# Factored graph-attention kernel: reworked loads, prefetch, source-term broadcast, buffer sharing and the adjacency guard

A Trainium2 kernel in Tile, reviewed for correctness before it was run.

## The reference

~~~python
import numpy as np
import jax
import jax.numpy as jnp
def _softmax(x, axis=-1):
    return jax.nn.softmax(x, axis=axis)
def _gelu(x):
    return jax.nn.gelu(x, approximate=True)
def _silu(x):
    return jax.nn.silu(x)
def _sigmoid(x):
    return jax.nn.sigmoid(x)
def _layernorm(x, axis=-1, eps=1e-5):
    m = jnp.mean(x, axis=axis, keepdims=True)
    v = jnp.var(x, axis=axis, keepdims=True)
    return (x - m) / jnp.sqrt(v + eps)
def _scatter_add(tgt, idx, src, axis=0):
    return tgt.at[idx].add(src)
def _segment_sum(src, seg, n):
    return jax.ops.segment_sum(src, seg, n)
kernel_name = 'mk_adj_preln_d4_adj_256_40b308'
def setup_inputs(seed: int = 0):
    np.random.seed(seed)
    _w = jnp.asarray
    def _rec_inputs():
        import jax
        import jax.numpy as jnp
        _gk = jax.random.key(seed)
        x = -0.0002928 + 1 * jax.random.normal(jax.random.fold_in(_gk, 1), (16, 1024, 256), jnp.float32)
        _a = jax.random.bernoulli(jax.random.fold_in(_gk, 2), 0.015625, (16, 1024, 1024))
        _a = jnp.logical_or(_a, jnp.swapaxes(_a, -1, -2))
        _a = jnp.logical_or(_a, jnp.eye(1024, dtype=bool))
        adj = _a.astype(jnp.int32)
        return x, adj
    x, adj = _rec_inputs()
    def _L0_gnn_setup():
        import jax, jax.numpy as jnp
        import numpy as np
        key = jax.random.key(seed)
        k1, k2, k3, k4 = jax.random.split(key, 4)
        B, N, F, U = (8, 2048, 256, 256)
        x = jax.random.normal(k1, (B, N, F), dtype=jnp.float32)
        adj = jax.random.randint(k2, (B, N, N), 0, 2, dtype=jnp.int32)
        W_msg = jax.random.normal(k3, (F, U), dtype=jnp.float32) / np.sqrt(F)
        W_upd = jax.random.normal(k4, (F, U), dtype=jnp.float32) / np.sqrt(F)
        bias = jnp.zeros((U,), dtype=jnp.float32)
        return {'x': x, 'adj': adj, 'W_msg': W_msg, 'W_upd': W_upd, 'bias': bias}
    _L0_gnn_all = _L0_gnn_setup()
    _L0_gnn_in = {k: v for k, v in _L0_gnn_all.items() if k in ('W_msg', 'W_upd', 'bias', )}
    del _L0_gnn_all
    def _L1_gnn_setup():
        import jax, jax.numpy as jnp
        import numpy as np
        B, N, D = (8, 1024, 256)
        H, HO = (4, 64)
        T = 5
        NEG = -1000000000.0
        EPS = 1e-06
        key = jax.random.key(seed)
        ks = jax.random.split(key, 6)
        nodes_embed = jax.random.normal(ks[0], (B, N, D), dtype=jnp.float32)
        node_adj = jax.random.randint(ks[1], (B, N, N), 0, T + 1)
        W = jax.random.normal(ks[2], (H, D, HO), dtype=jnp.float32) * (1.0 / np.sqrt(D))
        a_src = jax.random.normal(ks[3], (H, T, HO), dtype=jnp.float32) * 0.1
        a_dst = jax.random.normal(ks[4], (H, T, HO), dtype=jnp.float32) * 0.1
        bias = jnp.zeros((H, HO), dtype=jnp.float32)
        ln_gamma = jnp.ones((H, HO), dtype=jnp.float32)
        ln_beta = jnp.zeros((H, HO), dtype=jnp.float32)
        return {'nodes_embed': nodes_embed, 'node_adj': node_adj, 'W': W, 'a_src': a_src, 'a_dst': a_dst, 'bias': bias, 'ln_gamma': ln_gamma, 'ln_beta': ln_beta}
    _L1_gnn_all = _L1_gnn_setup()
    _L1_gnn_in = {k: v for k, v in _L1_gnn_all.items() if k in ('W', 'a_src', 'a_dst', 'bias', 'ln_gamma', 'ln_beta', )}
    del _L1_gnn_all
    def _L2_gnn_setup():
        import jax, jax.numpy as jnp
        import numpy as np
        NEG_INF = -1000000000.0
        LRELU_ALPHA = 0.2
        key = jax.random.key(seed)
        k1, k2, k3, k4, k5 = jax.random.split(key, 5)
        B, N, Din, H, F = (8, 1024, 256, 4, 64)
        X = jax.random.normal(k1, (B, N, Din), dtype=jnp.float32)
        A = jax.random.randint(k2, (B, N, N), 0, 2).astype(jnp.int32)
        W = jax.random.normal(k3, (Din, H * F), dtype=jnp.float32) * np.sqrt(2.0 / (Din + H * F))
        a_src = jax.random.normal(k4, (H, F), dtype=jnp.float32) * np.sqrt(2.0 / (1 + F))
        a_dst = jax.random.normal(k5, (H, F), dtype=jnp.float32) * np.sqrt(2.0 / (1 + F))
        return {'X': X, 'A': A, 'W': W, 'a_src': a_src, 'a_dst': a_dst}
    _L2_gnn_all = _L2_gnn_setup()
    _L2_gnn_in = {k: v for k, v in _L2_gnn_all.items() if k in ('W', 'a_src', 'a_dst', )}
    del _L2_gnn_all
    def _L3_gnn_setup():
        import jax, jax.numpy as jnp
        import numpy as np
        NEG_INF = -1000000000.0
        LEAKY_SLOPE = 0.2
        key = jax.random.key(seed)
        k1, k2, k3, k4 = jax.random.split(key, 4)
        B, N, D_in, D_out = (8, 2048, 256, 256)
        x = jax.random.normal(k1, (B, N, D_in), dtype=jnp.float32)
        adj_matrix = jax.random.randint(k2, (B, N, N), 0, 2, dtype=jnp.int32)
        W = jax.random.normal(k3, (D_out, D_in), dtype=jnp.float32) / np.sqrt(D_in)
        a = jax.random.normal(k4, (1, 2 * D_out), dtype=jnp.float32) / np.sqrt(2 * D_out)
        return {'x': x, 'adj_matrix': adj_matrix, 'W': W, 'a': a}
    _L3_gnn_all = _L3_gnn_setup()
    _L3_gnn_in = {k: v for k, v in _L3_gnn_all.items() if k in ('W', 'a', )}
    del _L3_gnn_all
    return {
        "x": x,
        "adj": adj,
        "L0_gnn_W_msg": _L0_gnn_in["W_msg"],
        "L0_gnn_W_upd": _L0_gnn_in["W_upd"],
        "L0_gnn_bias": _L0_gnn_in["bias"],
        "L1_gnn_W": _L1_gnn_in["W"],
        "L1_gnn_a_src": _L1_gnn_in["a_src"],
        "L1_gnn_a_dst": _L1_gnn_in["a_dst"],
        "L1_gnn_bias": _L1_gnn_in["bias"],
        "L1_gnn_ln_gamma": _L1_gnn_in["ln_gamma"],
        "L1_gnn_ln_beta": _L1_gnn_in["ln_beta"],
        "L2_gnn_W": _L2_gnn_in["W"],
        "L2_gnn_a_src": _L2_gnn_in["a_src"],
        "L2_gnn_a_dst": _L2_gnn_in["a_dst"],
        "L3_gnn_W": _L3_gnn_in["W"],
        "L3_gnn_a": _L3_gnn_in["a"],
    }
def reference(x, adj, L0_gnn_W_msg, L0_gnn_W_upd, L0_gnn_bias, L1_gnn_W, L1_gnn_a_src, L1_gnn_a_dst, L1_gnn_bias, L1_gnn_ln_gamma, L1_gnn_ln_beta, L2_gnn_W, L2_gnn_a_src, L2_gnn_a_dst, L3_gnn_W, L3_gnn_a):
    import jax
    import jax.numpy as jnp
    def _L0_gnn_ref(x, adj, W_msg, W_upd, bias):
        import jax, jax.numpy as jnp
        import numpy as np
        a = adj.astype(x.dtype)
        h = jnp.einsum('bnf,fu->bnu', x, W_msg)
        msg_sum = jnp.einsum('bij,biu->bju', a, h)
        deg = jnp.sum(a, axis=1)
        messages = jnp.where(deg[..., None] > 0, msg_sum / jnp.maximum(deg, 1.0)[..., None], 0.0)
        out = jnp.einsum('bnf,fu->bnu', x, W_upd) + messages + bias
        return jax.nn.relu(out)
    def _L1_gnn_ref(nodes_embed, node_adj, W, a_src, a_dst, bias, ln_gamma, ln_beta):
        import jax, jax.numpy as jnp
        import numpy as np
        B, N, D = (8, 1024, 256)
        H, HO = (4, 64)
        T = 5
        NEG = -1000000000.0
        EPS = 1e-06
        h = jnp.einsum('bnd,hde->bhne', nodes_embed, W)
        e_src = jnp.einsum('bhne,hte->bhtn', h, a_src)
        e_dst = jnp.einsum('bhne,hte->bhtn', h, a_dst)
        n_types = a_src.shape[1]
        weight = jnp.zeros(h.shape[:2] + (h.shape[2], h.shape[2]), dtype=h.dtype)
        for t in range(n_types):
            mask = (node_adj == t + 1).astype(h.dtype)[:, None]
            weight = weight + mask * (e_src[:, :, t, :, None] + e_dst[:, :, t, None, :])
        weight = jax.nn.leaky_relu(weight, negative_slope=0.01)
        weight = jnp.where(node_adj[:, None] == 0, NEG, weight)
        attention = jax.nn.softmax(weight, axis=-1)
        dst = jnp.einsum('bhij,bhje->bhie', attention, h) + bias[None, :, None, :]
        out = jax.nn.relu(dst) + h
        mu = out.mean(axis=-1, keepdims=True)
        var = out.var(axis=-1, keepdims=True)
        out = (out - mu) / jnp.sqrt(var + EPS) * ln_gamma[None, :, None, :] + ln_beta[None, :, None, :]
        b, hh, n, e = out.shape
        return out.transpose(0, 2, 1, 3).reshape(b, n, hh * e)
    def _L2_gnn_ref(X, A, W, a_src, a_dst):
        import jax, jax.numpy as jnp
        import numpy as np
        NEG_INF = -1000000000.0
        LRELU_ALPHA = 0.2
        B, N, _ = X.shape
        H, F = a_src.shape
        Wh = (X @ W).reshape(B, N, H, F)
        e_src = jnp.einsum('bnhf,hf->bnh', Wh, a_src)
        e_dst = jnp.einsum('bjhf,hf->bjh', Wh, a_dst)
        e = jax.nn.leaky_relu(e_src[:, :, None, :] + e_dst[:, None, :, :], LRELU_ALPHA)
        mask = (A > 0)[..., None]
        e = jnp.where(mask, e, NEG_INF)
        alpha = jax.nn.softmax(e, axis=2)
        Hout = jnp.einsum('bijh,bjhf->bihf', alpha, Wh)
        Hout = jax.nn.elu(Hout)
        return Hout.reshape(B, N, H * F)
    def _L3_gnn_ref(x, adj_matrix, W, a):
        import jax, jax.numpy as jnp
        import numpy as np
        NEG_INF = -1000000000.0
        LEAKY_SLOPE = 0.2
        h = jnp.einsum('bnd,od->bno', x, W)
        D = h.shape[-1]
        a_left, a_right = (a[0, :D], a[0, D:])
        e = (h @ a_left)[:, :, None] + (h @ a_right)[:, None, :]
        e = jnp.where(e > 0, e, LEAKY_SLOPE * e)
        e = jnp.where(adj_matrix == 0, NEG_INF, e)
        alpha = jax.nn.softmax(e, axis=-1)
        return jnp.einsum('bij,bjd->bid', alpha, h)
    h = jnp.maximum(_layernorm(x, axis=-1), 0.0)
    x = x + _L0_gnn_ref(h, adj, L0_gnn_W_msg, L0_gnn_W_upd, L0_gnn_bias)
    h = jnp.maximum(_layernorm(x, axis=-1), 0.0)
    x = x + _L1_gnn_ref(h, adj, L1_gnn_W, L1_gnn_a_src, L1_gnn_a_dst, L1_gnn_bias, L1_gnn_ln_gamma, L1_gnn_ln_beta)
    h = jnp.maximum(_layernorm(x, axis=-1), 0.0)
    x = x + _L2_gnn_ref(h, adj, L2_gnn_W, L2_gnn_a_src, L2_gnn_a_dst)
    h = jnp.maximum(_layernorm(x, axis=-1), 0.0)
    x = x + _L3_gnn_ref(h, adj, L3_gnn_W, L3_gnn_a)
    return x
~~~

## The kernel before

This version passed the check below.

Parts that the change does not touch are left out, as marked.

~~~python
from contextlib import ExitStack
import concourse.bass as bass
import concourse.tile as tile
from concourse import mybir
from concourse.masks import make_identity
from concourse._compat import with_exitstack
F32 = mybir.dt.float32
F32R = mybir.dt.float32r
BF16 = mybir.dt.bfloat16
I32 = mybir.dt.int32
U8 = mybir.dt.uint8
AF = mybir.ActivationFunctionType
ALU = mybir.AluOpType
AX = mybir.AxisListType
PSUM = bass.MemoryType.PSUM
P = 128
LN_EPS = 1e-5
HEAD_LN_EPS = 1e-6
NEG = -1e30
TERM_MAX = 30.0
PB = 4
P3B = 8
LAG = 75.0
@with_exitstack
def tile_general(
    ctx: ExitStack,
    tc: tile.TileContext,
    x: bass.AP,
    adj: bass.AP,
    w_msg: bass.AP,
    w_upd: bass.AP,
# ... lines 32 to 44 left out
):
    nc = tc.nc
    B, N, D = x.shape
    H, _, E = w1.shape
    T = a_src1.shape[1]
    NB = N // P
    KC = D // P
    NH = N // 512
    HP = H // 2
    NS1 = H * T
    WCOLS = D + NS1
    const = ctx.enter_context(tc.tile_pool(name="const", bufs=1))
    graph = ctx.enter_context(tc.tile_pool(name="graph", bufs=2))
    work = ctx.enter_context(tc.tile_pool(name="work", bufs=2))
    small = ctx.enter_context(tc.tile_pool(name="small", bufs=4))
    ps_e = ctx.enter_context(tc.tile_pool(name="ps_e", bufs=2, space=PSUM))
    ps_t = ctx.enter_context(tc.tile_pool(name="ps_t", bufs=2, space=PSUM))
    ps_a = ctx.enter_context(tc.tile_pool(name="ps_a", bufs=2, space=PSUM))
    def load_x(b):
        t = graph.tile([P, NB, D], F32, tag="x", name="x_t", bufs=1)
        nc.sync.dma_start(t, x[bass.ds(b, 1)].rearrange("o (n p) f -> p (o n) f", p=P))
        return t
    def load_adj(b, ib):
        t = graph.tile([P, N], I32, tag="adj", name=f"adj_{ib}", bufs=NB + 2)
        nc.sync.dma_start(t, adj[bass.ds(b, 1), ib * P : (ib + 1) * P, :].rearrange("o p n -> p (o n)"))
        return t
    ident = const.tile([P, P], F32, name="ident")
    make_identity(nc, ident)
    mhalf = const.tile([P, NB], F32, name="mhalf")
    nc.gpsimd.memset(mhalf, -0.5)
    w0_sb = const.tile([P, KC, 2 * D], F32, name="w0_sb")
    nc.scalar.dma_start(w0_sb[:, :, :D], w_msg.rearrange("(c p) u -> p c u", p=P))
    nc.scalar.dma_start(w0_sb[:, :, D:], w_upd.rearrange("(c p) u -> p c u", p=P))
    w1_sb = const.tile([P, KC, WCOLS], F32, name="w1_sb")
# ... lines 79 to 83 left out
    w2_sb = const.tile([P, KC, D + H], F32, name="w2_sb")
    nc.scalar.dma_start(w2_sb[:, :, :D], w2.rearrange("(c p) f -> p c f", p=P))
    w3_nat = const.tile([P, KC, D], F32, name="w3_nat")
    nc.scalar.dma_start(w3_nat, w3.rearrange("(c p) d -> p c d", p=P))
    w3_sb = const.tile([P, KC, D + 1], F32, name="w3_sb")
    wd1 = const.tile([P, KC, NS1], F32, name="wd1")
    wd2 = const.tile([P, KC, H], F32, name="wd2")
    wd3 = const.tile([P, KC, 1], F32, name="wd3")
    def rows(ap, name):
        t = const.tile([P, D], F32, name=name)
        nc.scalar.dma_start(t, bass.AP(tensor=ap.tensor, offset=ap.offset, ap=[[0, P], [1, D]]))
        return t
    bias0_sb = rows(bias0, "bias0_sb")
# ... lines 97 to 99 left out
    def fold(w_sb, a_src, a_dst, wd_sb, nt, name):
        ns = H * nt
        wa = ps_a.tile([P, KC, 2 * ns], F32, tag="acc", name=f"wa_{name}")
        wts, bds = [], []
        for c in range(KC):
            a_in = const.tile([2 * ns, P], F32, name=f"a_in_{name}_{c}")
            nc.gpsimd.memset(a_in, 0.0)
            for s, a in enumerate((a_src, a_dst)):
                for h in range(2 * c, 2 * c + 2):
                    r, o = s * ns + h * nt, (h % 2) * E
                    nc.scalar.dma_start(a_in[r : r + nt, o : o + E], a[h])
            pt = ps_t.tile([P, 4, P], F32, tag="tp", name=f"pt_{name}_{c}")
            nc.tensor.transpose(pt[:, 0, : 2 * ns], a_in, ident[: 2 * ns, : 2 * ns])
            for k in range(KC):
                nc.tensor.transpose(pt[:, 1 + k, :], w_sb[:, k, c * P : (c + 1) * P], ident)
            bd = const.tile([P, 2 * ns], F32, name=f"bd_{name}_{c}")
            nc.vector.tensor_copy(bd, pt[:, 0, : 2 * ns])
            wt = const.tile([P, KC, P], F32, name=f"wt_{name}_{c}")
            nc.vector.tensor_copy(wt, pt[:, 1 : 1 + KC, :])
            wts.append(wt)
            bds.append(bd)
        for k in range(KC):
            for c in range(KC):
                nc.tensor.matmul(wa[:, k, :], wts[c][:, k, :], bds[c], start=(c == 0), stop=(c == KC - 1))
        nc.vector.tensor_copy(w_sb[:, :, D:], wa[:, :, :ns])
        nc.vector.tensor_copy(wd_sb, wa[:, :, ns:])
# ... lines 126 to 134 left out
    a3_sb = const.tile([P, KC, 2], F32, name="a3_sb")
# ... lines 136 to 139 left out
    wa3 = ps_a.tile([P, KC, 2], F32, tag="acc", name="wa3")
    for k in range(KC):
        for c in range(KC):
            nc.tensor.matmul(
                wa3[:, k, :], w3_nat[:, c, k * P : (k + 1) * P], a3_sb[:, c, :], start=(c == 0), stop=(c == KC - 1)
            )
    nc.vector.tensor_copy(w3_sb[:, :, D:], wa3[:, :, 0:1])
    nc.vector.tensor_copy(wd3, wa3[:, :, 1:2])
    for k in range(KC):
        pt = ps_t.tile([P, 4, P], F32, tag="tp", name=f"pt3_{k}")
        for c in range(KC):
            nc.tensor.transpose(pt[:, c, :], w3_nat[:, c, k * P : (k + 1) * P], ident)
        nc.vector.tensor_copy(w3_sb[:, k, :D].rearrange("p (c o) -> p c o", c=KC), pt[:, :KC, :])
    def rsqrt(dst, var, eps, n):
        nc.gpsimd.tensor_scalar(dst, var, eps, None, op0=ALU.add)
        nc.gpsimd.tensor_tensor(dst, dst, mhalf[:, :n], op=ALU.pow)
    def norm_t(xs, u):
        mv = small.tile([P, NB, 2], F32, tag="mv", name=f"mv_{u}")
        for ib in range(NB):
            st = small.tile([P, 6], F32, tag="st", name=f"st_{u}_{ib}")
            nc.vector.bn_stats(st, xs[:, ib, :])
            nc.vector.bn_aggr(mv[:, ib, :], st)
        rstd = small.tile([P, NB], F32, tag="rstd", name=f"rstd_{u}")
        rsqrt(rstd, mv[:, :, 1], LN_EPS, NB)
        shift = small.tile([P, NB], F32, tag="shift", name=f"shift_{u}")
        nc.vector.scalar_tensor_tensor(shift, mv[:, :, 0], -1.0, rstd, op0=ALU.mult, op1=ALU.mult)
        ht = graph.tile([P, KC, N], F32, tag="ht", name=f"ht_{u}", bufs=1)
        for i2 in range(NB // 2):
            pt = ps_t.tile([P, 2, KC, P], F32, tag="tp", name=f"pth_{u}_{i2}")
            for k in range(2):
                ib = 2 * i2 + k
                hn = work.tile([P, D], F32, tag="hn", name=f"hn_{u}_{ib}", bufs=3)
                nc.scalar.activation(
                    hn, xs[:, ib, :], AF.Relu, bias=shift[:, ib : ib + 1], scale=rstd[:, ib : ib + 1]
                )
                for c in range(KC):
                    nc.tensor.transpose(pt[:, k, c, :], hn[:, c * P : (c + 1) * P], ident)
            for c in range(KC):
                dst = ht[:, c, i2 * 2 * P : (i2 + 1) * 2 * P].rearrange("p (k i) -> p k i", k=2)
                (nc.vector.tensor_copy if c else nc.scalar.copy)(dst, pt[:, :, c, :])
        return ht
    def project(ht, ib, w_sb, ncols, u):
        ps = ps_a.tile([P, 512], F32, tag="acc", name=f"pj_{u}_{ib}")
# ... lines 183 to 187 left out
    def project_all(ht, w_sb, ncols, u):
        wh = graph.tile([P, NB, WCOLS], F32, tag="wh", name=f"wh_{u}")
# ... lines 190 to 193 left out
    def target_row(ht, wd_sb, n, u):
        row = graph.tile([P, N], F32, tag="row", name=f"row_{u}_{n}", bufs=12)
        ps = ps_e.tile([P, N], F32, tag="e", name=f"pr_{u}_{n}")
# ... lines 197 to 207 left out
    def neg_mask(a, op, neg, u):
        t = work.tile([P, N], F32, tag="neg", name=f"neg_{u}")
        nc.vector.tensor_scalar(t, a, 0.0, neg, op0=op, op1=ALU.mult)
        return t
    def leaky_max(w, slope, u):
        nc.vector.scalar_tensor_tensor(w, w, slope, w, op0=ALU.mult, op1=ALU.max)
        nm = small.tile([P, 1], F32, tag="nm", name=f"nm_{u}")
        nc.vector.tensor_reduce(nm, w, AX.X, ALU.max, negate=True)
        return nm
    def attend(w, nm, den, acc, wh, lo, hi, u):
        nc.scalar.activation(w, w, AF.Exp, bias=nm, accum_out=den)
        pt_sb = work.tile([P, NB, P], F32, tag="pt_sb", name=f"pt_sb_{u}")
        for q in range(NB // 4):
            pt = ps_t.tile([P, 4, P], F32, tag="tp", name=f"ptp_{u}_{q}")
# ... lines 222 to 235 left out
    def layer0(xs, adjs):
        af = []
        for ib in range(NB):
            t = graph.tile([P, N], F32, tag="row", name=f"af_{ib}", bufs=12)
# ... lines 240 to 242 left out
        hm = graph.tile([P, NB, WCOLS], F32, tag="wh", name=f"hm")
        nc.gpsimd.memset(hm[:, :, D : D + 1], 1.0)
        upd = graph.tile([P, NB, WCOLS], F32, tag="wh", name=f"upd")
# ... lines 246 to 249 left out
        for jb in range(NB):
            ps = ps_a.tile([P, 512], F32, tag="acc", name=f"ms_{jb}")
# ... lines 252 to 259 left out
            dg = small.tile([P, 3], F32, tag="dg", name=f"dg_{jb}")
# ... lines 261 to 265 left out
            o = work.tile([P, D], F32, tag="o", name=f"o0_{jb}", bufs=3)
# ... lines 267 to 270 left out
    def layer1(xs, adjs):
# ... lines 272 to 274 left out
        def score(hp, ib, k):
# ... lines 276 to 280 left out
            if k == 0:
                masks["neg"] = neg_mask(adjs[ib], ALU.is_equal, NEG, u)
                for t in range(T):
                    masks[t] = work.tile([P, N], U8, tag=f"mask{t}", name=f"mask{t}_{u}")
                    nc.vector.tensor_scalar(masks[t], adjs[ib], float(t + 1), None, op0=ALU.is_equal)
            w = work.tile([P, N], F32, tag="w", name=f"w_{u}", bufs=4)
            nc.gpsimd.tensor_copy(w, masks["neg"])
            for t in range(T):
                n = D + h * T + t
                e = ps_e.tile([P, N], F32, tag="e", name=f"e_{u}_{t}")
                nc.scalar.activation(e, rows1[h, t], AF.Identity, bias=wh[:, ib, n : n + 1])
                nc.vector.copy_predicated(w, masks[t], e)
            return w, leaky_max(w, 0.01, u)
        def product(hp, ib, k, w, nm):
            h = 2 * hp + k
            u = f"1_{h}_{ib}"
            if k == 0:
                accs["ps"] = ps_a.tile([P, 2, E], F32, tag="acc", name=f"av_{u}")
                accs["den"] = small.tile([P, 2], F32, tag="den", name=f"den_{u}")
# ... lines 300 to 304 left out
            rden = small.tile([P, 2], F32, tag="rden", name=f"rden_{u}")
            nc.vector.reciprocal(rden, den)
            o = work.tile([P, 2, E], F32, tag="o", name=f"o1_{u}", bufs=3)
            of = o.rearrange("p k e -> p (k e)")
            for j in range(2):
                c = (2 * hp + j) * E
                nc.vector.scalar_tensor_tensor(
                    o[:, j, :], ps[:, j, :], rden[:, j : j + 1], bias1_sb[:, c : c + E], op0=ALU.mult, op1=ALU.add
                )
            nc.vector.scalar_tensor_tensor(of, of, 0.0, wh[:, ib, lo:hi], op0=ALU.max, op1=ALU.add)
            mv = small.tile([P, 2, 2], F32, tag="mvh", name=f"mvh_{u}")
            for j in range(2):
                st = small.tile([P, 6], F32, tag="st", name=f"sth_{u}_{j}")
                nc.vector.bn_stats(st, o[:, j, :])
                nc.vector.bn_aggr(mv[:, j, :], st)
            rstd = small.tile([P, 2], F32, tag="rstdh", name=f"rstdh_{u}")
            rsqrt(rstd, mv[:, :, 1], HEAD_LN_EPS, 2)
            for j in range(2):
                nc.vector.tensor_scalar(
                    o[:, j, :], o[:, j, :], mv[:, j, 0:1], rstd[:, j : j + 1], op0=ALU.subtract, op1=ALU.mult
                )
            nc.gpsimd.tensor_mul(of, of, gamma_sb[:, lo:hi])
            nc.gpsimd.tensor_add(of, of, beta_sb[:, lo:hi])
            nc.gpsimd.tensor_add(xs[:, ib, lo:hi], xs[:, ib, lo:hi], of)
        pipelined([(hp, ib, k) for hp in range(HP) for ib in range(NB) for k in range(2)], score, product)
    def plain_score(row, bias, neg, slope, u):
        w = work.tile([P, N], F32, tag="w", name=f"w_{u}", bufs=4)
        nc.scalar.activation(w, row, AF.Identity, bias=bias)
        nc.gpsimd.tensor_add(w, w, neg)
        return w, leaky_max(w, slope, u)
    def layer2(xs, adjs):
        ht = norm_t(xs, f"2")
# ... lines 337 to 344 left out
        def product(ib, h, w, nm):
            u = f"2_{ib}_{h}"
            if h == 0:
                held["ps"] = ps_a.tile([P, H, E], F32, tag="acc", name=f"av_{u}")
                held["den"] = small.tile([P, H], F32, tag="den", name=f"den_{u}")
# ... lines 350 to 353 left out
            rden = small.tile([P, H], F32, tag="rden", name=f"rden_{u}")
            nc.vector.reciprocal(rden, den)
            o = work.tile([P, D], F32, tag="o", name=f"o2_{u}", bufs=3)
            for j in range(H):
                nc.vector.tensor_scalar(
                    o[:, j * E : (j + 1) * E], ps[:, j, :], rden[:, j : j + 1], None, op0=ALU.mult
                )
            ex = work.tile([P, D], F32, tag="ex", name=f"ex_{u}")
            nc.vector.tensor_scalar(ex, o, 0.0, None, op0=ALU.min)
            nc.scalar.activation(ex, ex, AF.Exp)
            nc.vector.tensor_scalar(ex, ex, -1.0, None, op0=ALU.add)
            nc.vector.scalar_tensor_tensor(ex, o, 0.0, ex, op0=ALU.max, op1=ALU.add)
            nc.vector.tensor_add(xs[:, ib, :], xs[:, ib, :], ex)
        pipelined([(ib, h) for ib in range(NB) for h in range(H)], score, product)
    def layer3(b, xs, adjs):
# ... lines 369 to 375 left out
        def product(ib, w, nm):
            u = f"3_{ib}"
            ps = ps_a.tile([P, 512], F32, tag="acc", name=f"av_{u}")
            den = small.tile([P, 2], F32, tag="den", name=f"den_{u}")
            attend(w, nm, den[:, 0:1], ps[:, :D], wh, 0, D, u)
            nc.vector.reciprocal(den[:, 1:2], den[:, 0:1])
            o = work.tile([P, D], F32, tag="o", name=f"o3_{u}", bufs=3)
            nc.vector.scalar_tensor_tensor(o, ps[:, :D], den[:, 1:2], xs[:, ib, :], op0=ALU.mult, op1=ALU.add)
            nc.sync.dma_start(out[bass.ds(b, 1), ib * P : (ib + 1) * P, :].rearrange("o p f -> p (o f)"), o)
        pipelined([(ib,) for ib in range(NB)], score, product)
    with tc.For_i(0, B, 1) as b:
        x_t = load_x(b)
        adj_t = [load_adj(b, ib) for ib in range(NB)]
        layer0(x_t, adj_t)
# ... lines 390 to 393 left out
def tile_factored(
    ctx: ExitStack,
    tc: tile.TileContext,
    x: bass.AP,
    adj: bass.AP,
    w_msg: bass.AP,
    w_upd: bass.AP,
# ... lines 401 to 414 left out
):
    nc = tc.nc
    B, N, D = x.shape
    H, _, E = w1.shape
    NB = N // P
    KC = D // P
    E1 = E + 1
    HC = H * E1
    WC = HC + H
    CB = 2
    const = ctx.enter_context(tc.tile_pool(name="fconst", bufs=1))
    acc_p = ctx.enter_context(tc.tile_pool(name="facc", bufs=2, space=PSUM))
    mm_p = ctx.enter_context(tc.tile_pool(name="fmm", bufs=2, space=PSUM))
    tp_p = ctx.enter_context(tc.tile_pool(name="ftp", bufs=2, space=PSUM))
    ident = const.tile([P, P], F32, name="f_ident")
    make_identity(nc, ident)
    mhalf = const.tile([P, NB], F32, name="f_mhalf")
    nc.gpsimd.memset(mhalf, -0.5)
    ones = const.tile([P, 1], F32, name="f_ones")
    nc.gpsimd.memset(ones, 1.0)
    pad = const.tile([P, NB, P], F32, name="f_pad")
    nc.gpsimd.memset(pad, 0.0)
    chk = const.tile([P, B * NB], F32, name="f_chk")
    mx = const.tile([P, B * 9], F32, name="f_mx")
    rdn = const.tile([P, B * NB], F32, name="f_rdn")
    def rows(ap, name):
        t = const.tile([P, D], F32, name=name)
        nc.scalar.dma_start(t, bass.AP(tensor=ap.tensor, offset=ap.offset, ap=[[0, P], [1, D]]))
        return t
    w0_sb = const.tile([P, KC, 2 * D], F32, name="f_w0")
# ... lines 445 to 450 left out
    w1_sb = const.tile([P, KC, WC], F32, name="f_w1")
    w2_sb = const.tile([P, KC, WC], F32, name="f_w2")
    w3_sb = const.tile([P, KC, D + 2], F32, name="f_w3")
    with tc.tile_pool(name="fsetup", bufs=1) as setup:
        w1_nat = setup.tile([P, KC, D], F32, name="w1_nat")
# ... lines 456 to 460 left out
        w2_nat = setup.tile([P, KC, D], F32, name="w2_nat")
        nc.scalar.dma_start(w2_nat, w2.rearrange("(c p) f -> p c f", p=P))
        w3_nat = setup.tile([P, KC, D], F32, name="w3_nat")
        nc.scalar.dma_start(w3_nat, w3.rearrange("(c p) d -> p c d", p=P))
        def fold(w_nat, w_sb, a_src, a_dst, name):
            wa = mm_p.tile([P, KC, 2 * H], F32, tag="mm", name=f"wa_{name}")
            wts, bds = [], []
            for c in range(KC):
                a_in = setup.tile([2 * H, P], F32, name=f"fa_in_{name}_{c}")
                nc.gpsimd.memset(a_in, 0.0)
                for s, a in enumerate((a_src, a_dst)):
                    for h in range(2 * c, 2 * c + 2):
                        o = (h % 2) * E
                        nc.scalar.dma_start(a_in[s * H + h : s * H + h + 1, o : o + E], a[h : h + 1, :])
                pt = tp_p.tile([P, 4, P], F32, tag="tp", name=f"fpt_{name}_{c}")
                nc.tensor.transpose(pt[:, 0, : 2 * H], a_in, ident[: 2 * H, : 2 * H])
                for k in range(KC):
                    nc.tensor.transpose(pt[:, 1 + k, :], w_nat[:, k, c * P : (c + 1) * P], ident)
                bd = setup.tile([P, 2 * H], F32, name=f"fbd_{name}_{c}")
                nc.vector.tensor_copy(bd, pt[:, 0, : 2 * H])
                wt = setup.tile([P, KC, P], F32, name=f"fwt_{name}_{c}")
                nc.vector.tensor_copy(wt, pt[:, 1 : 1 + KC, :])
                wts.append(wt)
                bds.append(bd)
            for k in range(KC):
                for c in range(KC):
                    nc.tensor.matmul(wa[:, k, :], wts[c][:, k, :], bds[c], start=(c == 0), stop=(c == KC - 1))
            for k in range(KC):
                v = w_sb[:, k, :HC].rearrange("p (h e) -> p h e", e=E1)
# ... lines 490 to 494 left out
        a3_sb = setup.tile([P, KC, 2], F32, name="fa3_sb")
# ... lines 496 to 499 left out
        wa3 = mm_p.tile([P, KC, 2], F32, tag="mm", name="fwa3")
        for k in range(KC):
            for c in range(KC):
                nc.tensor.matmul(
                    wa3[:, k, :], w3_nat[:, c, k * P : (k + 1) * P], a3_sb[:, c, :], start=(c == 0), stop=(c == KC - 1)
                )
        nc.vector.tensor_copy(w3_sb[:, :, D:], wa3)
        for k in range(KC):
            pt = tp_p.tile([P, 4, P], F32, tag="tp", name=f"fpt3_{k}")
            for c in range(KC):
                nc.tensor.transpose(pt[:, c, :], w3_nat[:, c, k * P : (k + 1) * P], ident)
            nc.vector.tensor_copy(w3_sb[:, k, :D].rearrange("p (c o) -> p c o", c=KC), pt[:, :KC, :])
    graph = ctx.enter_context(tc.tile_pool(name="fgraph", bufs=2))
    work = ctx.enter_context(tc.tile_pool(name="fwork", bufs=2))
    small = ctx.enter_context(tc.tile_pool(name="fsmall", bufs=4))
    def load_x(b):
        t = graph.tile([P, NB, D], F32, tag=f"x{b % 2}", name=f"x_{b}", bufs=1)
        nc.sync.dma_start(t, x[b].rearrange("(n p) f -> p n f", p=P))
        return t
    def load_adjr(b, g):
        t = work.tile([P, NB, CB * P], F32R, tag="adjr", name=f"adjr_{b}_{g}", bufs=2)
        nc.gpsimd.dma_start(
            t, adj[b, :, g * CB * P : (g + 1) * CB * P].rearrange("(n p) j -> p n j", p=P)
        )
        return t
    def load_nat(b, ib):
        t = work.tile([P, N], BF16, tag="nat", name=f"nat_{b}_{ib}", bufs=2)
        nc.gpsimd.dma_start(t, adj[b, ib * P : (ib + 1) * P, :])
        return t
    def mask_block(b, ib, nat, mask_t):
        nc.sync.dma_start_transpose(mask_t[:, :, ib * P : (ib + 1) * P], nat)
        k = b * NB + ib
        nc.scalar.activation(nat, nat, AF.Square, bias=mhalf[:, 0:1], accum_out=chk[:, k : k + 1])
    def norm_t(xs, lane, u):
        ht = graph.tile([P, KC, N], F32, tag=f"ht{lane}", name=f"ht_{u}", bufs=1)
        for hf in range(2):
            ibs = range(hf * NB // 2, (hf + 1) * NB // 2)
            nh = NB // 2
            mv = small.tile([P, nh, 2], F32, tag="mv", name=f"mv_{u}_{hf}")
            for k, ib in enumerate(ibs):
                st = small.tile([P, 6], F32, tag="st", name=f"st_{u}_{ib}")
                nc.vector.bn_stats(st, xs[:, ib, :])
                nc.vector.bn_aggr(mv[:, k, :], st)
            rstd = small.tile([P, nh], F32, tag="rstd", name=f"rstd_{u}_{hf}")
            nc.gpsimd.tensor_scalar(rstd, mv[:, :, 1], LN_EPS, None, op0=ALU.add)
            nc.gpsimd.tensor_tensor(rstd, rstd, mhalf[:, :nh], op=ALU.pow)
            shift = small.tile([P, nh], F32, tag="shift", name=f"shift_{u}_{hf}")
            nc.vector.scalar_tensor_tensor(shift, mv[:, :, 0], -1.0, rstd, op0=ALU.mult, op1=ALU.mult)
            yield 1.0
            for i2 in range(2):
                pt = tp_p.tile([P, 2, KC, P], F32, tag="tp", name=f"pth_{u}_{hf}_{i2}")
                for k in range(2):
                    q = 2 * i2 + k
                    ib = ibs[q]
                    hn = work.tile([P, D], F32, tag="hn", name=f"hn_{u}_{ib}", bufs=2)
                    nc.scalar.activation(
                        hn, xs[:, ib, :], AF.Relu, bias=shift[:, q : q + 1], scale=rstd[:, q : q + 1]
                    )
                    for c in range(KC):
                        nc.tensor.transpose(pt[:, k, c, :], hn[:, c * P : (c + 1) * P], ident)
                i0 = ibs[2 * i2] * P
                dst = ht[:, :, i0 : i0 + 2 * P].rearrange("p c (k i) -> p k c i", k=2)
                nc.scalar.copy(dst, pt)
                yield 0.8
        return ht
    def project(ps, ht, ib, w_sb, lo, hi):
        for c in range(KC):
            nc.tensor.matmul(
                ps[:, : hi - lo],
                ht[:, c, ib * P : (ib + 1) * P],
# ... lines 570 to 573 left out
    def terms(wh, lane, nh, slope, ecol, scol, k, u):
        ed = wh[:, :, ecol::E1][:, :, :nh] if nh > 1 else wh[:, :, ecol : ecol + 1]
        es = wh[:, :, scol : scol + nh]
        nc.vector.tensor_reduce(mx[:, k : k + 1], ed, AX.XY, ALU.max)
        nc.vector.tensor_reduce(mx[:, k + 1 : k + 2], ed, AX.XY, ALU.min, negate=True)
        nc.vector.tensor_reduce(mx[:, k + 2 : k + 3], es, AX.XY, ALU.max)
        tt = small.tile([P, NB, nh], F32, tag="tt", name=f"tt_{u}", bufs=3)
        nc.scalar.activation(tt, ed, AF.Exp, scale=-(1.0 - slope))
        nc.scalar.activation(ed, ed, AF.Exp)
        nc.vector.tensor_copy(pad.rearrange("p n (h o) -> p n h o", o=32)[:, :, :nh, 0], es)
        r4 = work.tile([P, N], F32, tag=f"r4{lane}", name=f"r4_{u}", bufs=1)
        for g in range(2):
            pt = tp_p.tile([P, 4, P], F32, tag="tp", name=f"pr_{u}_{g}")
            for q in range(4):
                nc.tensor.transpose(pt[:, q, :], pad[:, 4 * g + q, :], ident)
            nc.scalar.activation(
                r4[:, g * 512 : (g + 1) * 512], pt.rearrange("p q i -> p (q i)"), AF.Exp, scale=1.0 - slope
            )
        def spread(h):
            r = work.tile([P, N], F32, tag=f"r{lane}", name=f"r_{u}_{h}", bufs=2)
            nc.gpsimd.partition_broadcast(r, r4[32 * h : 32 * h + 1, :])
            return r
        return tt, spread
    def layer0(b, xs, adjr, mask_t):
        u = f"0_{b}"
        ht = yield from norm_t(xs, b % 2, u)
        hi = graph.tile([P, NB, WC], F32R, tag=f"wide{b % 2}", name=f"hi_{b}", bufs=2)
        lo = graph.tile([P, NB, WC], F32R, tag=f"wide{b % 2}", name=f"lo_{b}", bufs=2)
        nc.gpsimd.memset(hi[:, :, D : D + 1].bitcast(F32), 1.0)
        nc.gpsimd.memset(hi[:, :, D + 1 : D + 2].bitcast(F32), 0.0)
        for ib in range(NB):
            ps = mm_p.tile([P, 512], F32, tag="mm", name=f"pj_{u}_{ib}")
            project(ps, ht, ib, w0_sb, 0, D)
            nc.scalar.copy(hi[:, ib, :D], ps[:, :D])
            nc.vector.tensor_tensor(lo[:, ib, :D], ps[:, :D], hi[:, ib, :D].bitcast(F32), op=ALU.subtract)
            mask_block(b, ib, load_nat(b, ib), mask_t)
            yield 1.2
        for jb in range(NB):
            g, q = divmod(jb, CB)
            if g not in adjr:
                adjr[g] = load_adjr(b, g)
            if q == 0 and g + 1 < NB // CB and g + 1 not in adjr:
                adjr[g + 1] = load_adjr(b, g + 1)
            ps = mm_p.tile([P, 512], F32, tag="mm", name=f"ms_{b}_{jb}")
            for ib in range(NB):
                a = adjr[g][:, ib, q * P : (q + 1) * P]
                nc.tensor.matmul(ps[:, : D + 2], a, hi[:, ib, : D + 2], start=(ib == 0), stop=False)
                nc.tensor.matmul(ps[:, :D], a, lo[:, ib, :D], start=False, stop=(ib == NB - 1))
            pu = tp_p.tile([P, 512], F32, tag="tp", name=f"up_{b}_{jb}")
            project(pu, ht, jb, w0_sb, D, 2 * D)
            dg = small.tile([P, 2], F32, tag="dg", name=f"dg_{b}_{jb}")
            nc.vector.tensor_scalar(dg[:, 0:1], ps[:, D : D + 1], 1.0, None, op0=ALU.max)
            nc.vector.reciprocal(dg[:, 1:2], dg[:, 0:1])
            o = work.tile([P, D], F32, tag="o", name=f"o0_{b}_{jb}", bufs=3)
            nc.vector.scalar_tensor_tensor(o, ps[:, :D], dg[:, 1:2], bias0_sb, op0=ALU.mult, op1=ALU.add)
            nc.vector.tensor_tensor(o, o, pu[:, :D], op=ALU.add)
            nc.vector.scalar_tensor_tensor(xs[:, jb, :], o, 0.0, xs[:, jb, :], op0=ALU.max, op1=ALU.add)
            yield 2.4
    def heads(b, l, xs, mask_t, w_sb, slope, epilogue, keep):
        u = f"{l}_{b}"
        ht = yield from norm_t(xs, b % 2, u)
        wh = graph.tile([P, NB, WC], F32, tag=f"wide{b % 2}", name=f"wh_{u}", bufs=2)
        for ib in range(NB):
            ps = mm_p.tile([P, 512], F32, tag="mm", name=f"pj_{u}_{ib}")
            project(ps, ht, ib, w_sb, 0, WC)
            nc.scalar.copy(wh[:, ib, :], ps[:, :WC])
            yield 1.0
        tt, spread = terms(wh, b % 2, H, slope, E, HC, (b * 3 + l - 1) * 3, u)
        yield 1.0
        xw = graph.tile([P, NB, WC], F32, tag=f"wide{b % 2}", name=f"xw_{u}", bufs=2) if keep else wh
        whv = wh[:, :, :HC].rearrange("p n (h e) -> p n h e", e=E1)
        xwv = xw[:, :, :HC].rearrange("p n (h e) -> p n h e", e=E1)
        for g in range(2):
            s = slice(4 * g, 4 * g + 4)
            ex = whv[:, s, :, E:E1]
            nc.vector.tensor_tensor(xwv[:, s, :, :E], whv[:, s, :, :E], ex.to_broadcast([P, 4, H, E]), op=ALU.mult)
            if keep:
                nc.vector.tensor_copy(xwv[:, s, :, E:E1], ex)
        yield 1.0
        held = None
        coming = spread(0)
        for h in range(H):
            r = coming
            lead = min(h * E1, HC - P)
            ps = acc_p.tile([P, 2, 512], F32, tag="acc", name=f"av_{u}_{h}")
            for jb in range(NB):
                w = work.tile([P, N], F32, tag="p", name=f"p_{u}_{h}_{jb}", bufs=PB)
                nc.vector.scalar_tensor_tensor(
                    w, r, tt[:, jb, h : h + 1], mask_t[:, jb, :], op0=ALU.max, op1=ALU.mult
                )
                for ib in range(NB):
                    g, q = divmod(ib, 4)
                    nc.tensor.matmul(
                        ps[:, g, q * P : (q + 1) * P],
                        w[:, ib * P : (ib + 1) * P],
                        xw[:, jb, lead : lead + P],
                        start=(jb == 0 and q == 0),
                        stop=(jb == NB - 1 and q == 3),
                    )
                yield 1.2
                if jb == 1 and h + 1 < H:
                    coming = spread(h + 1)
                if jb == 2 and held is not None:
                    epilogue(*held)
                    held = None
                    yield 3.0
            held = (b, h, ps, wh, xs)
        epilogue(*held)
        yield 3.0
    def weighted(ps, h, u):
# ... lines 684 to 686 left out
        rd = small.tile([P, 2, 4, 1], F32, tag="rd", name=f"rd_{u}")
        nc.vector.reciprocal(rd, v[:, :, :, E:E1])
        t = work.tile([P, NB, E], F32, tag="t", name=f"t_{u}", bufs=2)
        nc.vector.tensor_tensor(
            t.rearrange("p (g q) e -> p g q e", q=4),
            v[:, :, :, :E],
            rd.to_broadcast([P, 2, 4, E]),
            op=ALU.mult,
        )
        return t
    def epilogue1(b, h, ps, wh, xs):
        u = f"1_{b}_{h}"
        c = slice(h * E, (h + 1) * E)
        def row(t):
            return t[:, c].rearrange("p (o e) -> p o e", o=1).to_broadcast([P, NB, E])
        t = weighted(ps, h, u)
        nc.vector.tensor_tensor(t, t, row(bias1_sb), op=ALU.add)
        nc.vector.scalar_tensor_tensor(t, t, 0.0, wh[:, :, h * E1 : h * E1 + E], op0=ALU.max, op1=ALU.add)
        st = small.tile([P, NB, 6], F32, tag="sth", name=f"sth_{u}")
        for ib in range(NB):
            nc.vector.bn_stats(st[:, ib, :], t[:, ib, :])
        m = small.tile([P, 4, NB], F32, tag="mh", name=f"mh_{u}")
        nc.vector.tensor_tensor(m[:, 0, :], st[:, :, 1], st[:, :, 4], op=ALU.add)
        nc.vector.tensor_tensor(m[:, 1, :], st[:, :, 1], st[:, :, 4], op=ALU.subtract)
        nc.vector.tensor_tensor(m[:, 2, :], st[:, :, 2], st[:, :, 5], op=ALU.add)
        nc.vector.scalar_tensor_tensor(m[:, 1, :], m[:, 1, :], E / 4.0, m[:, 1, :], op0=ALU.mult, op1=ALU.mult)
        nc.vector.tensor_tensor(m[:, 2, :], m[:, 2, :], m[:, 1, :], op=ALU.add)
        rs = small.tile([P, NB], F32, tag="rsh", name=f"rsh_{u}")
        nc.gpsimd.tensor_scalar(rs, m[:, 2, :], 1.0 / E, HEAD_LN_EPS, op0=ALU.mult, op1=ALU.add)
        nc.gpsimd.tensor_tensor(rs, rs, mhalf, op=ALU.pow)
        nc.vector.scalar_tensor_tensor(m[:, 3, :], m[:, 0, :], -0.5, rs, op0=ALU.mult, op1=ALU.mult)
        y = t
        for ib in range(NB):
            nc.scalar.activation(
                y[:, ib, :], t[:, ib, :], AF.Identity, bias=m[:, 3, ib : ib + 1], scale=rs[:, ib : ib + 1]
            )
        nc.vector.tensor_tensor(y, y, row(gamma_sb), op=ALU.mult)
        nc.vector.tensor_tensor(y, y, row(beta_sb), op=ALU.add)
        nc.vector.tensor_tensor(xs[:, :, c], xs[:, :, c], y, op=ALU.add)
    def epilogue2(b, h, ps, wh, xs):
        u = f"2_{b}_{h}"
        c = slice(h * E, (h + 1) * E)
        t = weighted(ps, h, u)
        e = work.tile([P, NB, E], F32, tag="y", name=f"e_{u}", bufs=1)
        nc.scalar.activation(e, t, AF.Relu, scale=-1.0)
        nc.scalar.activation(e, e, AF.Exp, scale=-1.0)
        nc.vector.scalar_tensor_tensor(e, e, -1.0, t, op0=ALU.add, op1=ALU.max)
        nc.vector.tensor_tensor(xs[:, :, c], xs[:, :, c], e, op=ALU.add)
    def layer3(b, xs, mask_t):
        u = f"3_{b}"
        ht = yield from norm_t(xs, b % 2, u)
        wh = graph.tile([P, NB, WC], F32, tag=f"wide{b % 2}", name=f"wh_{u}", bufs=2)
        for ib in range(NB):
            ps = mm_p.tile([P, 512], F32, tag="mm", name=f"pj_{u}_{ib}")
# ... lines 741 to 744 left out
        for ib in range(NB):
            nc.scalar.activation(wh[:, ib, :D], wh[:, ib, :D], AF.Copy, scale=wh[:, ib, D : D + 1])
        r = spread(0)
        yield 1.0
        for hf in range(2):
            ws = []
            for jb in range(NB):
                w = work.tile([P, 512], F32, tag="p3", name=f"p_{u}_{hf}_{jb}", bufs=P3B)
                s = slice(hf * 512, (hf + 1) * 512)
                nc.vector.scalar_tensor_tensor(
                    w, r[:, s], tt[:, jb, 0:1], mask_t[:, jb, s], op0=ALU.max, op1=ALU.mult
                )
                ws.append(w)
            for q in range(4):
                ib = hf * 4 + q
                ps = mm_p.tile([P, 512], F32, tag="mm", name=f"av_{u}_{ib}")
                for jb in range(NB):
                    nc.tensor.matmul(
                        ps[:, : D + 1],
                        ws[jb][:, q * P : (q + 1) * P],
# ... lines 765 to 768 left out
                k = b * NB + ib
                nc.vector.reciprocal(rdn[:, k : k + 1], ps[:, D : D + 1])
                o = work.tile([P, D], F32, tag="o", name=f"o3_{u}_{ib}", bufs=3)
                nc.vector.scalar_tensor_tensor(
                    o, ps[:, :D], rdn[:, k : k + 1], xs[:, ib, :], op0=ALU.mult, op1=ALU.add
                )
                nc.sync.dma_start(out[b, ib * P : (ib + 1) * P, :], o)
                yield 3.6
    def lane_of(lane):
        todo = list(range(lane, B, 2))
        coming = {}
        def begin(b):
            coming[b] = (load_x(b), {0: load_adjr(b, 0)})
        for b in todo:
            if b not in coming:
                begin(b)
            xs, adjr = coming.pop(b)
            mask_t = graph.tile([P, NB, N], BF16, tag=f"mask{lane}", name=f"mask_{b}", bufs=1)
            yield from layer0(b, xs, adjr, mask_t)
            yield from heads(b, 1, xs, mask_t, w1_sb, 0.01, epilogue1, True)
            yield from heads(b, 2, xs, mask_t, w2_sb, 0.2, epilogue2, False)
            yield from layer3(b, xs, mask_t)
    lanes = [lane_of(0), lane_of(1)]
    clock = [0.0, LAG]
    while lanes:
# ... lines 794 to 797 left out
            lanes.pop(k)
            clock.pop(k)
    m = small.tile([P, 4], F32, tag="m", name="f_m")
    for k, (t, most) in enumerate(((chk, N / 4.0 + 1.0), (mx, TERM_MAX), (rdn, 1e30))):
        nc.vector.tensor_scalar(t, t, most, None, op0=ALU.is_le)
        nc.vector.tensor_reduce(m[:, k : k + 1], t, AX.X, ALU.min)
    nc.vector.tensor_reduce(m[:, 3:4], m[:, 0:3], AX.X, ALU.min)
    nc.vector.tensor_scalar(m[:, 3:4], m[:, 3:4], -1.0, 1.0, op0=ALU.mult, op1=ALU.add)
    ps = mm_p.tile([P, 512], F32, tag="mm", name="f_bad")
    nc.tensor.matmul(ps[0:1, 0:1], m[:, 3:4], ones, start=True, stop=True)
    nc.vector.tensor_copy(flag, ps[0:1, 0:1])
@with_exitstack
def kernel_body(ctx: ExitStack, tc: tile.TileContext, x: bass.AP, *args: bass.AP):
    nc = tc.nc
    keep = ctx.enter_context(tc.tile_pool(name="keep", bufs=1))
    flag = keep.tile([1, 1], I32, name="flag")
# ... lines 814 to 817 left out
_INS = [
    "x",
    "adj",
    "L0_gnn_W_msg",
    "L0_gnn_W_upd",
# ... lines 823 to 835 left out
def kernel(**inputs):
# ... lines 837 to 843 left out
    for name in _INS:
        a = _np.ascontiguousarray(inputs[name])
        arrays[f"in_{name}_dram"] = a
        args.append(nc.dram_tensor(f"in_{name}_dram", a.shape, _mybir.dt.from_np(a.dtype), kind="ExternalInput").ap())
    o = nc.dram_tensor("out_0_dram", arrays["in_x_dram"].shape, F32, kind="ExternalOutput").ap()
# ... lines 849 to 853 left out
~~~

## The change

The change lets each lane fetch the next graph's features and first two adjacency column blocks before its last layer, using three shared `x` slots and smaller rotating `adjr` tiles. The attention mask now comes from an uncast int32 load that ScalarE squares into bf16 before the DMA transpose, which takes the cast off the GpSimd queue. The source-term rows are transposed straight out of `wh`, stored in a small DRAM tile and broadcast back by DMA, replacing the padded copy and the GpSimd partition broadcast. The 0/1 test on the adjacency becomes the sum of squares minus the sum of degrees per graph, and layer 3 shares the `p` buffers with the attention layers.

~~~diff
--- before.py
+++ after.py
@@ -17,10 +17,10 @@
 LN_EPS = 1e-5
 HEAD_LN_EPS = 1e-6
 NEG = -1e30
 TERM_MAX = 30.0
-PB = 4
-P3B = 8
+PB = 6
+AB = 3
 LAG = 75.0
 @with_exitstack
 def tile_general(
     ctx: ExitStack,
@@ -420,22 +420,21 @@
     KC = D // P
     E1 = E + 1
     HC = H * E1
     WC = HC + H
-    CB = 2
     const = ctx.enter_context(tc.tile_pool(name="fconst", bufs=1))
     acc_p = ctx.enter_context(tc.tile_pool(name="facc", bufs=2, space=PSUM))
     mm_p = ctx.enter_context(tc.tile_pool(name="fmm", bufs=2, space=PSUM))
     tp_p = ctx.enter_context(tc.tile_pool(name="ftp", bufs=2, space=PSUM))
+    dram = ctx.enter_context(tc.tile_pool(name="fdram", bufs=4, space=bass.MemoryType.DRAM))
     ident = const.tile([P, P], F32, name="f_ident")
     make_identity(nc, ident)
     mhalf = const.tile([P, NB], F32, name="f_mhalf")
     nc.gpsimd.memset(mhalf, -0.5)
     ones = const.tile([P, 1], F32, name="f_ones")
     nc.gpsimd.memset(ones, 1.0)
-    pad = const.tile([P, NB, P], F32, name="f_pad")
-    nc.gpsimd.memset(pad, 0.0)
     chk = const.tile([P, B * NB], F32, name="f_chk")
+    deg = const.tile([P, B * NB], F32, name="f_deg")
     mx = const.tile([P, B * 9], F32, name="f_mx")
     rdn = const.tile([P, B * NB], F32, name="f_rdn")
     def rows(ap, name):
         t = const.tile([P, D], F32, name=name)
@@ -512,25 +511,24 @@
     graph = ctx.enter_context(tc.tile_pool(name="fgraph", bufs=2))
     work = ctx.enter_context(tc.tile_pool(name="fwork", bufs=2))
     small = ctx.enter_context(tc.tile_pool(name="fsmall", bufs=4))
     def load_x(b):
-        t = graph.tile([P, NB, D], F32, tag=f"x{b % 2}", name=f"x_{b}", bufs=1)
+        t = graph.tile([P, NB, D], F32, tag="x", name=f"x_{b}", bufs=3)
         nc.sync.dma_start(t, x[b].rearrange("(n p) f -> p n f", p=P))
         return t
-    def load_adjr(b, g):
-        t = work.tile([P, NB, CB * P], F32R, tag="adjr", name=f"adjr_{b}_{g}", bufs=2)
-        nc.gpsimd.dma_start(
-            t, adj[b, :, g * CB * P : (g + 1) * CB * P].rearrange("(n p) j -> p n j", p=P)
-        )
+    def load_adjr(b, jb):
+        t = work.tile([P, NB, P], F32R, tag="adjr", name=f"adjr_{b}_{jb}", bufs=AB)
+        nc.gpsimd.dma_start(t, adj[b, :, jb * P : (jb + 1) * P].rearrange("(n p) j -> p n j", p=P))
         return t
     def load_nat(b, ib):
-        t = work.tile([P, N], BF16, tag="nat", name=f"nat_{b}_{ib}", bufs=2)
-        nc.gpsimd.dma_start(t, adj[b, ib * P : (ib + 1) * P, :])
+        t = work.tile([P, N], I32, tag="nat", name=f"nat_{b}_{ib}", bufs=2)
+        nc.sync.dma_start(t, adj[b, ib * P : (ib + 1) * P, :])
         return t
     def mask_block(b, ib, nat, mask_t):
-        nc.sync.dma_start_transpose(mask_t[:, :, ib * P : (ib + 1) * P], nat)
         k = b * NB + ib
-        nc.scalar.activation(nat, nat, AF.Square, bias=mhalf[:, 0:1], accum_out=chk[:, k : k + 1])
+        sq = work.tile([P, N], BF16, tag="sq", name=f"sq_{b}_{ib}", bufs=2)
+        nc.scalar.activation(sq, nat, AF.Square, accum_out=chk[:, k : k + 1])
+        nc.sync.dma_start_transpose(mask_t[:, :, ib * P : (ib + 1) * P], sq)
     def norm_t(xs, lane, u):
         ht = graph.tile([P, KC, N], F32, tag=f"ht{lane}", name=f"ht_{u}", bufs=1)
         for hf in range(2):
             ibs = range(hf * NB // 2, (hf + 1) * NB // 2)
@@ -579,20 +577,25 @@
         nc.vector.tensor_reduce(mx[:, k + 2 : k + 3], es, AX.XY, ALU.max)
         tt = small.tile([P, NB, nh], F32, tag="tt", name=f"tt_{u}", bufs=3)
         nc.scalar.activation(tt, ed, AF.Exp, scale=-(1.0 - slope))
         nc.scalar.activation(ed, ed, AF.Exp)
-        nc.vector.tensor_copy(pad.rearrange("p n (h o) -> p n h o", o=32)[:, :, :nh, 0], es)
         r4 = work.tile([P, N], F32, tag=f"r4{lane}", name=f"r4_{u}", bufs=1)
+        end = scol + nh
         for g in range(2):
             pt = tp_p.tile([P, 4, P], F32, tag="tp", name=f"pr_{u}_{g}")
             for q in range(4):
-                nc.tensor.transpose(pt[:, q, :], pad[:, 4 * g + q, :], ident)
+                nc.tensor.transpose(pt[:, q, :], wh[:, 4 * g + q, end - P : end], ident)
             nc.scalar.activation(
-                r4[:, g * 512 : (g + 1) * 512], pt.rearrange("p q i -> p (q i)"), AF.Exp, scale=1.0 - slope
+                r4[96:, g * 512 : (g + 1) * 512],
+                pt[96:].rearrange("p q i -> p (q i)"),
+                AF.Exp,
+                scale=1.0 - slope,
             )
+        rd = dram.tile([nh, N], F32, tag="rd", name=f"rd_{u}")
+        nc.scalar.dma_start(rd, r4[P - nh :, :])
         def spread(h):
             r = work.tile([P, N], F32, tag=f"r{lane}", name=f"r_{u}_{h}", bufs=2)
-            nc.gpsimd.partition_broadcast(r, r4[32 * h : 32 * h + 1, :])
+            nc.scalar.dma_start(r, rd[h : h + 1, :].to_broadcast([P, N]))
             return r
         return tt, spread
     def layer0(b, xs, adjr, mask_t):
         u = f"0_{b}"
@@ -608,22 +611,21 @@
             nc.vector.tensor_tensor(lo[:, ib, :D], ps[:, :D], hi[:, ib, :D].bitcast(F32), op=ALU.subtract)
             mask_block(b, ib, load_nat(b, ib), mask_t)
             yield 1.2
         for jb in range(NB):
-            g, q = divmod(jb, CB)
-            if g not in adjr:
-                adjr[g] = load_adjr(b, g)
-            if q == 0 and g + 1 < NB // CB and g + 1 not in adjr:
-                adjr[g + 1] = load_adjr(b, g + 1)
+            if jb + 2 < NB:
+                adjr[jb + 2] = load_adjr(b, jb + 2)
             ps = mm_p.tile([P, 512], F32, tag="mm", name=f"ms_{b}_{jb}")
             for ib in range(NB):
-                a = adjr[g][:, ib, q * P : (q + 1) * P]
+                a = adjr[jb][:, ib, :]
                 nc.tensor.matmul(ps[:, : D + 2], a, hi[:, ib, : D + 2], start=(ib == 0), stop=False)
                 nc.tensor.matmul(ps[:, :D], a, lo[:, ib, :D], start=False, stop=(ib == NB - 1))
             pu = tp_p.tile([P, 512], F32, tag="tp", name=f"up_{b}_{jb}")
             project(pu, ht, jb, w0_sb, D, 2 * D)
             dg = small.tile([P, 2], F32, tag="dg", name=f"dg_{b}_{jb}")
-            nc.vector.tensor_scalar(dg[:, 0:1], ps[:, D : D + 1], 1.0, None, op0=ALU.max)
+            k = b * NB + jb
+            nc.vector.tensor_copy(deg[:, k : k + 1], ps[:, D : D + 1])
+            nc.vector.tensor_scalar(dg[:, 0:1], deg[:, k : k + 1], 1.0, None, op0=ALU.max)
             nc.vector.reciprocal(dg[:, 1:2], dg[:, 0:1])
             o = work.tile([P, D], F32, tag="o", name=f"o0_{b}_{jb}", bufs=3)
             nc.vector.scalar_tensor_tensor(o, ps[:, :D], dg[:, 1:2], bias0_sb, op0=ALU.mult, op1=ALU.add)
             nc.vector.tensor_tensor(o, o, pu[:, :D], op=ALU.add)
@@ -748,9 +750,11 @@
         yield 1.0
         for hf in range(2):
             ws = []
             for jb in range(NB):
-                w = work.tile([P, 512], F32, tag="p3", name=f"p_{u}_{hf}_{jb}", bufs=P3B)
+                if jb % 2 == 0:
+                    pair = work.tile([P, 2, 512], F32, tag="p", name=f"p_{u}_{hf}_{jb}", bufs=PB)
+                w = pair[:, jb % 2, :]
                 s = slice(hf * 512, (hf + 1) * 512)
                 nc.vector.scalar_tensor_tensor(
                     w, r[:, s], tt[:, jb, 0:1], mask_t[:, jb, s], op0=ALU.max, op1=ALU.mult
                 )
@@ -777,17 +781,18 @@
     def lane_of(lane):
         todo = list(range(lane, B, 2))
         coming = {}
         def begin(b):
-            coming[b] = (load_x(b), {0: load_adjr(b, 0)})
+            if b < B:
+                coming[b] = (load_x(b), {k: load_adjr(b, k) for k in range(2)})
+        begin(lane)
         for b in todo:
-            if b not in coming:
-                begin(b)
             xs, adjr = coming.pop(b)
             mask_t = graph.tile([P, NB, N], BF16, tag=f"mask{lane}", name=f"mask_{b}", bufs=1)
             yield from layer0(b, xs, adjr, mask_t)
             yield from heads(b, 1, xs, mask_t, w1_sb, 0.01, epilogue1, True)
             yield from heads(b, 2, xs, mask_t, w2_sb, 0.2, epilogue2, False)
+            begin(b + 2)
             yield from layer3(b, xs, mask_t)
     lanes = [lane_of(0), lane_of(1)]
     clock = [0.0, LAG]
     while lanes:
@@ -797,9 +802,14 @@
         except StopIteration:
             lanes.pop(k)
             clock.pop(k)
     m = small.tile([P, 4], F32, tag="m", name="f_m")
-    for k, (t, most) in enumerate(((chk, N / 4.0 + 1.0), (mx, TERM_MAX), (rdn, 1e30))):
+    nc.vector.tensor_tensor(chk, chk, deg, op=ALU.subtract)
+    ps = mm_p.tile([P, 512], F32, tag="mm", name="f_sum")
+    nc.tensor.matmul(ps[:, : B * NB], ones.to_broadcast([P, P]), chk, start=True, stop=True)
+    tot = small.tile([P, B], F32, tag="tot", name="f_tot")
+    nc.vector.tensor_reduce(tot, ps[:, : B * NB].rearrange("p (b n) -> p b n", n=NB), AX.X, ALU.add)
+    for k, (t, most) in enumerate(((tot, 0.0), (mx, TERM_MAX), (rdn, 1e30))):
         nc.vector.tensor_scalar(t, t, most, None, op0=ALU.is_le)
         nc.vector.tensor_reduce(m[:, k : k + 1], t, AX.X, ALU.min)
     nc.vector.tensor_reduce(m[:, 3:4], m[:, 0:3], AX.X, ALU.min)
     nc.vector.tensor_scalar(m[:, 3:4], m[:, 3:4], -1.0, 1.0, op0=ALU.mult, op1=ALU.add)
~~~

## The check

The check is the build for the chip, then a run in the instruction-level simulator with its race detector on. The run must end, and the outputs must be finite and agree with the reference within bounds. The ways it can end:

A. it passes
B. a data race: two accesses to the same memory (SBUF, PSUM or DRAM) that nothing orders, a PSUM bank conflict among them
C. a semaphore race: a wait that different increments can meet, or an increment or clear that is not ordered with a wait and can change what the wait sees
D. deadlock or hang: instructions wait on each other for ever, whether the build finds the cycle, the simulator stops, or the run times out
E. NaN or inf turns up in an output or on the way
F. wrong values: finite, but they differ from the reference by more than the check allows
G. a read of memory that was never written or still holds another tile's data, or an access out of bounds
H. the build refuses the kernel: no space, an operand or instruction that the hardware rules do not allow, or a check of the builder such as low-precision accumulation
I. the chip stops the program with an error

## The review, before the run

**SBUF space.** This has the thinnest margin. The counts below are bytes per partition, rounded to 32.
- Constants fall by 3584: `pad` (4096) goes and `deg` (512) comes.
- The third `x` slot adds 8192.
- In `work`, `adjr` is −4096, `nat` +4096, `sq` +4096, `p` +8192 and `p3` −16384, which nets −4096.
- `tot` adds 256.

The net is +768. Summing all visible tiles gives about 211,904 before and 212,672 after. The Trainium skill's SBUF page puts the usable space near 208 KiB, which is 212,992. It fits with at most about 320 bytes left, provided no omitted line holds another tile.

**Slots of `adjr` (3, shared by both lanes).** `begin` takes two and layer 0 adds `adjr[jb + 2]`, so three are live. By the yields, a graph costs 34 + 65.6 + 65.6 + about 43, or about 208. Lane 0's second `begin` is at 165, and lane 1's layer 0 ended at 109. Lane 1's next `begin` is at 240.2, while lane 0 emits `jb = 7` at 239.8. A small shift would not deadlock. A foreign prefetch holds two slots, the third still cycles, and the two lanes' prefetches never overlap.

**Slots of `x` (3).** `x_3` is first written at 240, and `x_0`'s last reader is emitted by 208. `x_4` comes at 373, after `x_1` ends at 283. Code order is feasible, so no cycle forms.

**Slots of `p` (6).** Layer 3 holds four `pair` tiles across its yields. The other lane's attention tiles are each consumed in the step that writes them, so two slots are enough. `pair[:, jb % 2, :]` writes disjoint halves, and both shapes take 4 KiB.

**Transposed window.** `wh[:, 4 * g + q, end - P : end]` covers columns 136–263 for the heads and, assuming layer 3 passes `scol = D + 1`, 130–257 there. All these columns are written by the projection copies. The source columns land in the last `nh` partitions, which `r4[P - nh :, :]` stores. Rows 0–95 of `r4` stay unwritten but are never read. Partition start 96 with 32 partitions is legal.

**Overflow in unused rows.** `nc.scalar.activation(ed, ed, AF.Exp)` runs before the transposes, so partition 123 (126 in layer 3) receives the exponential of an exponential. In layer 2 it becomes inf only if head 3's target term exceeds ln(88.7 / 0.8), about 4.71. With terms of standard deviation near 1 or less, the expected maximum is about 3 to 4.5. Such a row would never be stored to `rd`, so outputs would stay finite. Layers 1 and 3 have smaller terms.

**DRAM round trip.** `rd` is a tile, so Tile orders the store before each `spread` read. The Trainium skill's DMA page says one queue does not order two DMAs, so that tracked wait is what matters. At most two `rd` tiles are live at once. `r` has two slots, and `spread(h + 1)` comes after the previous head's uses. `r4` is released after the store.

**Mask path.** The `nat` load has equal dtypes, so it may go on the sync queue. `Square` maps 0/1 to exact bf16, and `accum_out` goes to fp32 `chk`. The transpose reads `sq` through a tracked dependency. Only sync transposes, so there is a single crossbar stream. An int32 ScalarE input is the only new operand type.

**Guard.** Every column of `chk` and `deg` is written once. For integers, a² − a ≥ 0, and it is zero only for 0 and 1. The per-partition differences are small integers, so the all-ones fp32 product is exact and `tot` is exactly 0, which passes `is_le` 0.0. The output is [128, 128] in one bank. A zero-step stationary operand and a DRAM `to_broadcast` on dim 0 are builder questions; a tile's `to_broadcast` is already used in `weighted`.

**PSUM.** The pools still use 4 + 2 + 2 banks, and `f_sum` rotates through `mm`.

**Control.** `begin(b + 2)` stops at `B`, every `coming.pop(b)` has an entry, and no visible line still uses `CB`, `P3B` or `pad`.

Least trusted: the SBUF total, then the doubled exponential.

Chances: A 80%, B 3%, C 1%, D 2%, E 3%, F 2%, G 1%, H 7%, I 1%.

Forecast: A

## The result

The version passed the check. It also gave the right result on a Trainium2 chip.

## Why

The version built, ran to its end, agreed with the reference, and was right on the chip. No earlier try or cut-down run is shown, so the reasons below come from the code, and each slip named is not run.

**The source row through DRAM.** `nc.scalar.dma_start(rd, r4[P - nh :, :])` writes `rd`, and `nc.scalar.dma_start(r, rd[h : h + 1, :].to_broadcast([P, N]))` reads it. Both go on the scalar queue, which does not order their data. What orders them is that `rd` comes from the `dram` pool, so Tile tracks the write and makes each read wait. A raw DRAM address outside that tracking would have left the read free to pass the write.

**Which rows are valid.** The window `end - P : end` ends at the last source column, so the transpose puts the `nh` source terms in the last `nh` partitions. The exponential writes `r4[96:, ...]`, and the store takes rows 124–127 for the heads or 127 in layer 3. A store starting below row 96 would have read bytes never written.

In the heads, row 123 holds an exponential of an exponential, because `nc.scalar.activation(ed, ed, AF.Exp)` comes first. It is not stored, so even a large value there cannot reach an output.

The source columns lie outside `ed`, so they are still raw when transposed. When `xw` is `wh`, the in-place multiply follows the transposes in code, and Tile keeps that order.

**Shared `p` buffers.** Layer 3 writes four `pair` tiles and reads them over four `q` steps, yielding between them. The other lane's `w` tiles are written in those gaps. `PB = 6` leaves two slots for them, which suffices because slots come from a free pool. With `PB = 4`, a `w` earlier in code would wait for a `pair` whose last readers, the `q = 3` matmuls, stand later in code. The kernel would then depend on the scheduler moving those matmuls ahead. Whether that would end in a deadlock is not settled.

**`adjr` and `x`.** Layer 0 keeps at most three column blocks live, since `jb + 2` is loaded while `jb` and `jb + 1` wait. By the review's yield count, which has to estimate layer 3 because some of its lines are left out, lane 0 loads its last block of the second graph at `jb = 5`, near time 235. Lane 1's `begin` comes near 240. Three `x` slots cover two active graphs and one prefetched graph.

**The guard.** `chk` holds row sums of squares and `deg` holds column sums, both in fp32. Their difference, summed over a graph, is the sum of a² − a, which is zero exactly when every integer entry is 0 or 1. The reference makes `adj` symmetric, so row and column sums agree entry by entry and every difference is already exactly 0. Had the two been compared per entry, an asymmetric 0/1 graph whose row and column sums differ would have tripped the guard. Summing first avoids that.

**Space.** The change trades `pad`, a quarter of the `adjr` space and `p3` for an `x` slot, `sq`, wider `nat`, two `p` slots, `deg` and `tot`. The build accepted it. By the review's count, one more 4 KiB `p` or `adjr` slot would not have fitted.

**Not settled.** The exact slack is unknown because some lines are left out. `kernel_body` holds a `flag`, and lines after it are left out. If that flag selects `tile_general`, a guard that tripped needlessly could still end in right values, so a pass alone does not show that the guard stayed quiet. The symmetric input also leaves the guard's summation untested on nonzero differences.

## On a chip

A simulator pass leaves open whether DMA completion on silicon respects the store to `rd` before its broadcast reads, since the Trainium skill's DMA page says that one queue does not order two DMAs and only the completion semaphore does. Here the chip run gave the right result, which agrees with the tracked wait, but one right run does not rule out a race and does not show which path gave the output.

## The review in hindsight

The forecast was right. The deciding step was treating `rd` as a tracked tile: "`rd` is a tile, so Tile orders the store before each `spread` read". With it went the partition count showing that only rows 124–127, or 127, leave `r4`. Those closed the data race and the unwritten read with code lines.

Two steps were thinner than they look. "so two slots are enough" for `p` holds only because slots are taken from a free pool. Under strict rotation a `w` tile would have had to wait for a held `pair`, and the review did not say this.

On the guard, "The per-partition differences are small integers" is true, but the reference builds a symmetric `adj`, so each difference is exactly zero. The review also did not note that a tripped guard might hide behind the general path. The SBUF total was rightly marked least trusted: the build confirms that it fits, not the 320 bytes.

## What to carry to other kernels

When a broadcast is moved through DRAM, look for a tracked dependency or a completion wait between store and reload, because sharing a queue does not order them. When two phases of interleaved work share a tag, count the tiles one phase holds across its yields and check that the other still has free slots. When an operand is replaced by a window of a larger tile, map each window column to its partition and confirm that only valid rows are stored. Where a guard may choose a fallback path, correct output alone does not show which path ran.
